# A change to a kernel

A Trainium2 kernel in Tile. Each change is traced through the code before it is run; then its result is given, and at the end why.

## The inputs

From the reference program:

~~~python
kernel_name = 'mk_conv_preact_d2_conv_nchw16_9132c0'
~~~

The reference program's inputs, by name, type and shape:

~~~text
x: float32 [4, 16, 256, 256]
L0_conv_conv_w: float32 [400, 16, 3, 3]
L0_conv_conv_b: float32 [400]
L1_conv_base_weight: float32 [16, 16, 9, 9]
L1_conv_spline_weight: float32 [16, 16, 9, 9, 8]
L1_conv_spline_scaler: float32 [16, 16, 9, 9]
L1_conv_bias_weight: float32 [16]
~~~

## The kernel

This version passes the check below. Parts that the changes do not touch are left out, as marked.

~~~python
from contextlib import ExitStack
from functools import partial
from itertools import chain
import concourse.bass as bass
import concourse.tile as tile
from concourse import mybir
from concourse._compat import with_exitstack
from concourse.hw_specs import get_activation_tables
from concourse.masks import make_identity
F32 = mybir.dt.float32
F32R = mybir.dt.float32r
AF = mybir.ActivationFunctionType
ALU = mybir.AluOpType
AX = mybir.AxisListType
PSUM = bass.MemoryType.PSUM
DRAM = bass.MemoryType.DRAM
@with_exitstack
def conv_preact_kernel(
    ctx: ExitStack,
    tc: tile.TileContext,
    x: bass.AP,
    conv_wt: bass.AP,
# ... lines 23 to 29 left out
):
    nc = tc.nc
    B, C, H, W = x.shape
    G = 8
    GC = C // G
    P = 128
    NH = H // P
    K = 5
    KK = K * K
    NL = C * KK
    PAD = K // 2
    HP = H + 2 * PAD
    NS = 8
    EPS = 1e-5
    CB = 4.0 ** (1.0 / 3.0)
    SW = 32
    NST = W // SW
    SP = SW + 2 * PAD
    CI = 8
    CX = 128
    JG = 4
    LAG = 1
    RP = P + 2
    CT = (W + 2) * RP
    QC = 4
    QW = W // (P // QC)
    QG = 4
    RT = 2
    NT = P // (RT * C)
    RD = RT + 2
    RU = 16
    NU = H // RU
    LAG1 = 2
    const = ctx.enter_context(tc.tile_pool(name="const", bufs=1))
    dram = ctx.enter_context(tc.tile_pool(name="dram", bufs=1, space=DRAM))
    hs = [dram.tile([NST, HP, C, SP], F32, name=f"hs{b}") for b in range(B)]
    hst = [[dram.tile([C, CT], F32, name=f"hst{b}_{h}") for h in range(NH)] for b in range(B)]
    hsl = [[dram.tile([C, 2, CT], F32, name=f"hsl{b}_{h}") for h in range(NH)] for b in range(B)]
    CP = H * W + 1024
    x1s = [dram.tile([2 * C, CP], F32, name=f"x1s{b}") for b in range(B)]
    ones = const.tile([P, P], F32, name="ones")
    nc.vector.memset(ones, 1.0 / P)
    mhalf = const.tile([P, G], F32, name="mhalf")
    nc.vector.memset(mhalf, -0.5)
    ub = const.tile([P, 1], F32, name="ub")
    SH = NS // 2
    ubrow = const.tile([1, 2, C, SH], F32, name="ubrow")
    for s in range(NS):
        nc.vector.memset(ubrow[:, s // SH, :, s % SH : s % SH + 1], CB * (3.5 - s))
    ident = const.tile([P, P], F32, name="ident")
    make_identity(nc, ident)
    sel = const.tile([C, 2, C, SH], F32, name="sel")
    for h in range(2):
        nc.vector.tensor_copy(sel[:, h], ident[0:C, 0:C].unsqueeze(2).to_broadcast([C, C, SH]))
    inside = const.tile([P, 2], F32, name="inside")
# ... lines 85 to 88 left out
    onec = const.tile([P, 1], F32, name="onec")
    nc.vector.memset(onec, 1.0)
    flag = const.tile([1, 1], mybir.dt.int32, name="flag")
    gsel_sb = const.tile([P, G], F32, name="gsel_sb")
    nc.sync.dma_start(gsel_sb, gsel)
    bias_sb = const.tile([P, 1], F32, name="bias_sb")
    nc.sync.dma_start(bias_sb[0 : 6 * C], bias_w)
    nc.sync.dma_start(bias_sb[6 * C : P], bias_w[0 : P - 6 * C])
    wm = const.tile([P, K, C, K], F32, name="wm")
    KT = 6 * C + 1
    wn = const.tile([KT, K, C, K], F32R, name="wn")
    wt = const.tile([P, RD, 3, RT, C], F32, name="wt")
    nc.gpsimd.memset(wt, 0.0)
    ws = const.tile([P, 2, 3, RT, C], F32, name="ws")
    nc.gpsimd.memset(ws, 0.0)
    edge = const.tile([P, 5], F32, name="edge")
    stat1 = ctx.enter_context(tc.tile_pool(name="stat1", bufs=1))
    NK = NH * W // CX
    st1 = [const.tile([P, 2, G, NK], F32, name=f"st1_{b}") for b in range(B)]
    def group_stats(pool, psum, st, name):
        mv = pool.tile([P, G, 2], F32, name=f"mv_{name}", tag="mv")
        for g in range(G):
            nc.vector.bn_aggr(mv[:, g, :], st[:, g].rearrange("p n s -> p (n s)"))
        mps = psum.tile([P, G], F32, name=f"mps_{name}", tag="qp")
        nc.tensor.matmul(mps, lhsT=ones, rhs=mv[:, :, 0], start=True, stop=True)
        mean = pool.tile([P, G], F32, name=f"mean_{name}", tag="mean")
        nc.vector.tensor_copy(mean, mps)
        d = pool.tile([P, G], F32, name=f"d_{name}", tag="d")
# ... lines 117 to 119 left out
        vps = psum.tile([P, G], F32, name=f"vps_{name}", tag="qp")
        nc.tensor.matmul(vps, lhsT=ones, rhs=d, start=True, stop=True)
        var = pool.tile([P, G], F32, name=f"var_{name}", tag="var")
        nc.vector.tensor_scalar(var, vps, EPS, None, ALU.add)
        rstd = pool.tile([P, G], F32, name=f"rstd_{name}", tag="rstd")
        nc.gpsimd.tensor_tensor(rstd, var, mhalf, ALU.pow)
        return mean, rstd
    cb = const.tile([P, 1], F32, name="cb")
    nc.vector.memset(cb, CB)
    def minus_r(r, t):
        nc.vector.tensor_scalar(r, t, cb, cb, ALU.min, ALU.subtract)
    def outer(s, t):
        nc.scalar.activation(s, t, AF.Square, scale=-0.5, bias=cb)
    def cubes(p, t, s):
        nc.vector.scalar_tensor_tensor(p, t, cb2, s, ALU.subtract, ALU.mult)
    def combine(f, p, q, op):
        nc.vector.scalar_tensor_tensor(f, p, 0.0, q, ALU.min, op)
    cb2 = const.tile([P, 1], F32, name="cb2")
    nc.vector.tensor_scalar(cb2, cb, 2.0, None, ALU.mult)
    def scales(b, psum):
        def small(n, name):
            return stat1.tile([P, n], F32, name=f"{name}_{b}", tag=f"{name}{b % 2}")
        sums, d, mz, p = small(2 * G, "sums"), small(G, "d"), small(G, "mz"), small(G, "p")
        q = stat1.tile([P, 12], F32, name=f"q_{b}", tag=f"q{b}")
# ... lines 144 to 148 left out
        part = 1.0 / (GC * CX * NK)
# ... lines 150 to 180 left out
    nrm = [const.tile([P, 2, G], F32, name=f"nrm{b}") for b in range(B)]
    nrz = [const.tile([P, 2, G], F32, name=f"nrz{b}") for b in range(B)]
    NIM = 3
    def norm_tiles(prep):
        xps = [prep.tile([P, QC, W + 2 * PAD], F32, name=f"xp{h}", bufs=1) for h in range(NH)]
        tts, his, los = [
            [prep.tile([P, NH, QG, RP], d, name=f"{v}{n}", bufs=1) for n in range(2)]
# ... lines 188 to 197 left out
    zero = const.tile([PAD * C, max(RP, NST * SP)], F32, name="zero")
    nc.vector.memset(zero, 0.0)
    zpad = const.tile([P, QC, PAD], F32, name="zpad")
# ... lines 201 to 224 left out
    NQ = QW // QG
    kept = [
        const.tile([P, C // QC * NQ, QG, 1], d, name=f"kept{i}") for i, d in enumerate((F32, F32R, F32R))
    ]
    def normalize(b, ptr, tiles, held=None, copier=None, part=None, dense=False):
        prep, xps, tts, his, los = tiles
        copier = copier or nc.scalar.copy
        moves = [(20 + 4 * i, f) for i, f in enumerate(zeros(b, nc.sync))]
        moves = moves if held is None and part is None else []
        parts = range(NH) if part is None else (part,)
        read = range(NH) if part != 1 else (1,)
        def move():
            for f in [f for i, f in moves if i <= 0]:
                f()
            moves[:] = [(i - 1, f) for i, f in moves if i > 0]
        def place(q, h):
            return xps[h if part is None else q % 2]
        def load(q, h):
            if held is None and q < C // QC:
                nc.sync.dma_start(
                    place(q, h)[:, :, PAD : PAD + W],
                    x[b, q * QC : (q + 1) * QC, h * P : (h + 1) * P, :].rearrange(
                        "c p w -> p c w"),
                )
        def put_rows(q, h, hsp):
            r0 = PAD + h * P
            nc.sync.dma_start(
                hs[b][:, r0 : r0 + P, q * QC : (q + 1) * QC, :].rearrange(
                    "s r c w -> r s (c w)"),
                hsp.rearrange("p s c w -> p s (c w)"),
            )
        def put_columns(q, n):
            g0 = n * QG
            for h in parts:
                for to, ti, t in ((hst, 0, tts[n]), (hsl, 0, his[n]), (hsl, 1, los[n])):
                    d = to[b][h]
                    m = 2 if to is hsl else 1
                    t = t if t.dtype == F32 else t.bitcast(F32)
                    nc.sync.dma_start(
                        bass.AP(
                            tensor=d.tensor,
                            offset=d.offset + q * QC * m * CT + ti * CT + (1 + g0) * RP,
                            ap=[[QW * RP, W // QW], [m * CT, QC], [1, QG * RP]],
                        ),
                        t[:, h].rearrange("p g r -> p (g r)"),
                    )
        def border(t):
            nc.scalar.copy(t[:, 1, :, 0:1], t[:, 0, :, P : P + 1])
            nc.scalar.copy(t[:, 0, :, RP - 1 :], t[:, 1, :, 1:2])
        hts = {}
        def rows(q):
            for h in read:
                xp = place(q, h) if held is None else held[h][:, q * QC : (q + 1) * QC]
                if part != 1:
                    hsp = prep.tile([P, NST, QC, SP], F32, name=f"hsp{b}_{q}_{h}", tag="hsp")
                ht = prep.tile([P, QW, W // QW, QC], F32, name=f"ht{b}_{q}_{h}", tag=f"ht{h}")
                hts[q, h] = ht
                for k in range(QC // GC):
                    g = q * (QC // GC) + k
                    kc = slice(k * GC, (k + 1) * GC)
                    how = dict(scale=nrm[b][:, 0, g : g + 1], bias=nrm[b][:, 1, g : g + 1])
                    if part != 1:
                        nc.scalar.activation(
                            hsp[:, :, kc, :].rearrange("p s c w -> p c s w"),
                            bass.AP(
                                tensor=xp.tensor, offset=xp.offset + k * GC * (W + 2 * PAD),
                                ap=[xp.ap[0], [W + 2 * PAD, GC], [SW, NST], [1, SP]],
                            ),
                            AF.Identity, **how,
                        )
                        if k == QC // GC - 1:
                            nc.scalar.copy(hsp[:, 0, :, 0:PAD], zpad)
                            nc.scalar.copy(hsp[:, NST - 1, :, PAD + SW :], zpad)
                            moves.append((4, partial(put_rows, q, h, hsp)))
                        yield
                    nc.scalar.activation(
                        ht[:, :, :, kc].rearrange("p g w c -> p c w g"),
                        xp[:, kc, PAD : PAD + W].rearrange("p c (w g) -> p c w g", g=QW),
                        AF.Identity, **how,
                    )
                    if k == QC // GC - 1:
                        moves.append((4, partial(load, q + (1 if part is None else 2), h)))
                    yield
        def columns(q, n, h):
            tp = ptr.tile([P, QG, P], F32, name=f"tp{b}_{q}_{n}_{h}", tag="tp")
            def copy(t, to, keep):
                if h in parts:
                    to(t[:, h, :, 1 : 1 + P], tp)
                if part == 1:
                    to(t[:, 1, :, 0:1], keep[:, q * NQ + n])
                elif h == 1:
                    to(t[:, 0, :, RP - 1 :], tp[:, :, 0:1])
                else:
                    to(t[:, 1, :, 0:1] if part is None else keep[:, q * NQ + n], tp[:, :, P - 1 :])
            for k in range(QG):
                nc.tensor.transpose(
                    tp[:, k, :], hts[q, h][:, n * QG + k].rearrange("p w c -> p (w c)"), ident
                )
            if not dense:
                yield
            copy(tts[n], copier, kept[0])
            copy(his[n], nc.scalar.copy, kept[1])
            if not dense:
                yield
            v = slice(1, 1 + P) if h in parts else slice(RP - 1, RP)
            to = h if h in parts else 0
            nc.vector.tensor_sub(
                los[n][:, to, :, v], tp[:, :, 0 : v.stop - v.start],
                his[n][:, to, :, v].bitcast(F32),
            )
            if part == 0 and h == 0:
                moves.append((1, partial(
                    nc.scalar.copy, kept[2][:, q * NQ + n], los[n][:, 0, :, P : P + 1]
                )))
            if part == 1:
                nc.scalar.copy(los[n][:, 1, :, 0:1], kept[2][:, q * NQ + n])
            if h == NH - 1:
                if part is None:
                    moves.append((5, partial(border, los[n])))
                moves.append((9 if part is None else 4, partial(put_columns, q, n)))
            yield
            yield
            yield
            yield
        for h in read:
            load(0, h)
            if part == 1:
                load(1, h)
        yield
        if part == 1:
            yield
        for _ in rows(0):
            move()
            yield
        for q in range(C // QC):
            ahead = rows(q + 1) if q + 1 < C // QC else iter(())
            for n in range(QW // QG):
                for h in read:
                    for k, _ in enumerate(columns(q, n, h)):
                        if k in ((1, 3) if dense else (2, 5)):
                            next(ahead, None)
                        move()
                        yield
            for _ in ahead:
                move()
                yield
        while moves:
            move()
            yield
    with tc.tile_pool(name="prep0", bufs=2) as prep, tc.tile_pool(
        name="pre", bufs=1
    ) as pre, tc.tile_pool(
        name="xin", bufs=3
    ) as xin, tc.tile_pool(name="stat", bufs=2) as stat, tc.tile_pool(
        name="pstat", bufs=1, space=PSUM
    ) as pstat, tc.tile_pool(name="ptr0", bufs=3, space=PSUM) as ptr0:
        tiles = norm_tiles(prep)
        held = [pre.tile([P, C, W + 2 * PAD], F32, name=f"held{h}") for h in range(NH)]
        def load_x(n):
            b, h = divmod(n, NH)
            if b == 0:
                t = held[h][:, :, PAD : PAD + W]
                nc.gpsimd.memset(held[h][:, :, 0:PAD], 0.0)
                nc.gpsimd.memset(held[h][:, :, PAD + W :], 0.0)
            else:
                t = xin.tile([P, C, W], F32, name=f"xin_{n}", tag="xin")
            nc.sync.dma_start(t, x[b, :, h * P : (h + 1) * P, :].rearrange("c p w -> p c w"))
            return t
        loaded = [load_x(n) for n in range(5)]
        wr = pre.tile([P, NL], F32, name="wr")
# ... lines 395 to 399 left out
        wnr = pre.tile([KT, NL], F32, name="wnr")
# ... lines 401 to 410 left out
        sw = pre.tile([P, 3, 9, nm], F32, name="sw")
        ss = pre.tile([P, 3, 9, nm], F32, name="ss")
# ... lines 413 to 421 left out
        bw = pre.tile([nm, 9, nm], F32, name="bw")
        nc.gpsimd.dma_start(bw, base_w)
        ups = pstat.tile([P, 1], F32, name="ups", tag="hps")
# ... lines 425 to 437 left out
        wps = pstat.tile([1, NL], F32, name="wps", tag="wps")
        def prepare0():
            def places(t):
                return t.rearrange("p (c m d) -> p m c d", c=C, m=K)
            wp = pre.tile([KT, K, C, K], F32, name="wp")
# ... lines 443 to 445 left out
            whi = pre.tile([KT, K, C, K], F32R, name="whi")
# ... lines 447 to 450 left out
            aw = pre.tile([P, 2, NL], F32, name="aw")
            nc.scalar.activation(aw[:, 0], wr, AF.Square)
            nc.scalar.activation(aw[0:KT, 1], wnr, AF.Square)
            times = pre.tile([KT, 1], F32, name="times")
# ... lines 455 to 459 left out
        def prepare1():
            nc.gpsimd.tensor_mul(sw, sw, ss)
            wc = pre.tile([P, 3, nm], F32, name="wc")
# ... lines 463 to 467 left out
            order = pre.tile([P, 2, C, SH], F32, name="order")
            nc.vector.tensor_copy(order, ident.rearrange("p (c h s) -> p h c s", h=2, s=SH))
            wcp = ptr0.tile([P, QG, P], F32, name="wcp", tag="tp").rearrange("p g w -> p (g w)")
# ... lines 471 to 475 left out
            wb1 = pre.tile([nm, nm], F32, name="wb1")
# ... lines 477 to 487 left out
        hm = pre.tile([P, B * NH], F32, name="hm")
        xq = pre.tile([P, C, W], F32R, name="xq")
        idr = pre.tile([P, P], F32R, name="idr")
        nc.scalar.copy(idr, ident)
        ahead = iter(())
        for b in range(B):
            st = stat.tile([P, G, NH * (GC if b == 0 else 1), 6], F32, name=f"st0_{b}", tag=f"st0{min(b, 1)}")
            for hf in range(NH):
# ... lines 496 to 509 left out
                sq = pstat.tile([P, W], F32, name=f"sq_{n}", tag="sq")
# ... lines 511 to 523 left out
            ms = stat.tile([P, 2], F32, name=f"ms_{b}", tag="ms")
# ... lines 525 to 543 left out
        hm1 = pre.tile([P, 1], F32, name="hm1")
        nc.vector.tensor_reduce(hm1, hm, AX.X, ALU.max)
        hps = pstat.tile([1, P], F32, name="hps", tag="hps")
        nc.tensor.matmul(hps, lhsT=hm1, rhs=ident, start=True, stop=True)
        bd = pre.tile([1, 3], F32, name="bd")
        nc.vector.tensor_reduce(bd[:, 0:1], hps, AX.X, ALU.max)
        nc.vector.tensor_scalar(bd[:, 0:1], bd[:, 0:1], 9.0, 1.0, ALU.mult, ALU.add)
        nc.vector.tensor_reduce(bd[:, 1:2], wps, AX.X, ALU.max)
        nc.vector.tensor_mul(bd[:, 2:3], bd[:, 0:1], bd[:, 1:2])
        nc.vector.tensor_scalar(bd[:, 2:3], bd[:, 2:3], 40.0 * 40.0, None, ALU.is_lt)
        nc.vector.tensor_copy(flag, bd[:, 2:3])
    def in_order(first, last):
        for i in nc.cur_bb.bb.instructions[first:]:
            if isinstance(i, (mybir.BassTileRelease, mybir.BassTilePoolBoundary)):
                continue
            if i.engine in last:
                behind(i, last[i.engine])
            last[i.engine] = i.name
        return last
    def behind(i, name):
        tc.add_manual_dep(
            i, name,
            mybir.DependencyInfo(
                mybir.DependencyClass.NoSync, mybir.DependencyReason.DATA
            ),
            reason="order",
        )
    def newest(engine):
        return [i for i in nc.cur_bb.bb.instructions if i.engine == engine][-1]
    SPE, ACTE, DVEE, POOLE = (
        mybir.EngineType.SP, mybir.EngineType.Activation, mybir.EngineType.DVE,
        mybir.EngineType.Pool,
    )
    def layer0(shift):
        arm = "g" if shift else ""
        marks = {}
        first = len(nc.cur_bb.bb.instructions)
        with tc.tile_pool(name=f"prep{arm}", bufs=2) as prep, tc.tile_pool(
            name=f"im{arm}", bufs=NIM
        ) as imp, tc.tile_pool(name=f"l0{arm}", bufs=2) as l0, tc.tile_pool(
            name=f"nd{arm}", bufs=3
        ) as ndp, tc.tile_pool(name=f"x1{arm}", bufs=3) as x1p, tc.tile_pool(name=f"ptr{arm}", bufs=1, space=PSUM) as ptr, tc.tile_pool(
            name=f"plog{arm}", bufs=3, space=PSUM
        ) as plog, tc.tile_pool(name=f"prc{arm}", bufs=1, space=PSUM) as prc:
            ans = [imp.tile([KT, CI * RP], F32R, name=f"an{n}{arm}", bufs=1) for n in range(NIM)]
            for t in ans:
                nc.vector.memset(t.bitcast(F32)[4 * C : KT], 1.0)
            tiles = norm_tiles(prep)
            strips = [(b, hf, s) for b in range(B) for hf in range(NH) for s in range(NST)]
            nci = SW // CI
            def load_im(n):
                b, hf, s = strips[n // nci]
                j0 = s * SW + n % nci * CI
                run = CI * RP - 2
                am = imp.tile([P, CI * RP], F32, name=f"am{n}{arm}", tag="am")
                d = hst[b][hf]
                for dj in range(3):
                    nd = 3 if dj < 2 else 2
                    nc.sync.dma_start(
                        am[dj * 3 * C : dj * 3 * C + nd * C, 0:run],
                        bass.AP(
                            tensor=d.tensor, offset=d.offset + (j0 + dj) * RP,
                            ap=[[CT, C], [1, nd], [1, run]],
                        ),
                    )
                an = ans[n % NIM]
                d = hsl[b][hf]
                for r in (0, 2 * C):
                    nc.sync.dma_start(
                        an.bitcast(F32)[r : r + 2 * C, 0:run],
                        bass.AP(
                            tensor=d.tensor, offset=d.offset + (j0 + 2) * RP + 2,
                            ap=[[CT, 2 * C], [1, run]],
                        ),
                    )
                return am, an
            def load_u(n):
                b, hf, s = strips[n]
                u = l0.tile([P, K, C, SP], F32, name=f"u_{n}{arm}", tag="u")
                for m in range(K):
                    r0 = hf * P + m
                    nc.sync.dma_start(u[:, m], hs[b][s, r0 : r0 + P])
                return u
            def load_xc(n):
                b, hf, s = strips[n]
                xc = x1p.tile([P, C, CX], F32, name=f"xc_{n}{arm}", tag="xc")
                nc.sync.dma_start(
                    xc, x[b, :, hf * P : (hf + 1) * P, s * SW : s * SW + CX].rearrange(
                        "c p w -> p c w")
                )
                return xc
            waiting, later, seeds = [], [], []
            def after(k, f, *args):
                later.append([k, partial(f, *args)])
            def step():
                due = [f for k, f in later if k == 0]
                later[:] = [[k - 1, f] for k, f in later if k > 0]
                for f in due:
                    f()
            def sums():
                nd, j, e, done = waiting.pop(0)
                nc.vector.tensor_reduce(
                    nd[:, :, :, j : j + JG].rearrange("p t c j -> p t j c"),
                    e.rearrange("p t j m c d -> p t j c m d"),
                    AX.XY, ALU.add,
                )
                if done is not None:
                    done()
            def finish(n, nd, xc):
                after(LAG + 2, seed, n, nd, xc)
            def seed(n, nd, xc):
                r = prc.tile([P, C, SW], F32, name=f"r_{n}{arm}", tag="r")
                nc.scalar.activation(r, nd[:, 0], AF.Ln)
                seeds[:1] = [newest(ACTE)]
                nc.scalar.activation(r, r, AF.Exp, scale=-1.0)
                after(1, divide, n, nd, xc, r)
            def divide(n, nd, xc, r):
                nc.vector.tensor_mul(nd[:, 0], nd[:, 0], r)
                after(1, refine, n, nd, xc, r)
            def refine(n, nd, xc, r):
                nc.vector.scalar_tensor_tensor(r, nd[:, 0], 2.0, r, ALU.subtract, ALU.mult)
                after(1, quotient, n, nd, xc, r)
            def quotient(n, nd, xc, r):
                nc.vector.tensor_mul(nd[:, 1], nd[:, 1], r)
                after(LAG + 2, apply, n, nd, xc)
            def apply(n, nd, xc):
                w0 = strips[n][2] * SW % CX
                v = xc[:, :, w0 : w0 + SW]
                nc.gpsimd.tensor_sub(v, v, nd[:, 1])
                seeds[1:] = [newest(POOLE)]
                if w0 + SW == CX:
                    if n == len(strips) - 1:
                        store(n, xc)
                        after(1, last_statistics, n, xc)
                    else:
                        for g in range(G):
                            after(1 + g, statistics, n, xc, g)
                        after(2, store, n, xc)
            def columns_of(n):
                b, hf, s = strips[n]
                return hf * (W // CX) + s * SW // CX
            def statistics(n, xc, g):
                b, hf, s = strips[n]
                z = x1p.tile([P, GC * CX], F32, name=f"z_{n}_{g}{arm}", tag="z", bufs=1)
                v = xc[:, g * GC : (g + 1) * GC, :].rearrange("p c w -> p (c w)")
                for t, f in enumerate((AF.Identity, AF.Square)):
                    nc.scalar.activation(
                        z, v, f, scale=nrm[b][:, 0, g : g + 1], bias=nrm[b][:, 1, g : g + 1],
                        accum_out=st1[b][:, t, g, columns_of(n) : columns_of(n) + 1],
                    )
            def last_statistics(n, xc):
                b, k = strips[n][0], columns_of(n)
                bs = stat1.tile([P, G, 6], F32, name=f"bs{arm}", tag="bs")
                mv = stat1.tile([P, G, 2], F32, name=f"mv{arm}", tag="mv")
                sq = stat1.tile([P, 2, G], F32, name=f"sq{arm}", tag="sq")
                for g in range(G):
                    nc.vector.bn_stats(
                        bs[:, g], xc[:, g * GC : (g + 1) * GC, :].rearrange("p c w -> p (c w)")
                    )
                    if g == 0:
                        seeds.append(newest(DVEE))
                for g in range(G):
                    nc.vector.bn_aggr(mv[:, g], bs[:, g])
                mul, add = nc.gpsimd.tensor_mul, nc.gpsimd.tensor_add
                mz, vz = sq[:, 0], sq[:, 1]
                mul(mz, mv[:, :, 0], nrm[b][:, 0])
                add(mz, mz, nrm[b][:, 1])
                mul(vz, mv[:, :, 1], nrm[b][:, 0])
                mul(vz, vz, nrm[b][:, 0])
                nc.gpsimd.tensor_scalar(st1[b][:, 0, :, k], mz, float(GC * CX), None, ALU.mult)
                mul(mz, mz, mz)
                add(vz, vz, mz)
                nc.gpsimd.tensor_scalar(st1[b][:, 1, :, k], vz, float(GC * CX), None, ALU.mult)
            def store(n, xc):
                b, hf, s = strips[n]
                c0 = s * SW + SW - CX
                v = x1s[b][:, W : W + H * W].rearrange("c (p w) -> p c w", w=W)
                queue = nc.gpsimd if n == len(strips) - 1 else nc.scalar
                for h in range(2):
                    queue.dma_start(
                        v[hf * P : (hf + 1) * P, h * C : (h + 1) * C, c0 : c0 + CX], xc
                    )
            nc.scalar.add_instruction(
# ... lines 727 to 730 left out
                    ),
                )
            )
            ims = [load_im(0)]
            us = [load_u(0)]
            ims.append(load_im(1))
            nxc, xc = load_xc(0), None
            ahead = iter(())
            for n, (b, hf, s) in enumerate(strips):
                if (hf, s) == (0, 0):
                    for _ in ahead:
                        pass
                    ahead = normalize(b + 1, ptr, tiles, dense=b == 0) if b + 1 < B else iter(())
                    if b == 0:
                        late = normalize(0, ptr, tiles, part=1, dense=True)
                        ahead = chain(late, ahead)
                    if b == B - 1:
                        bank = ptr.tile([P, QG, P], F32, name=f"ps{arm}", tag="tp")
                        first_scales = [scales(k, partial(lambda k: bank[:, k], k)) for k in range(2)]
                last = (hf, s) == (NH - 1, NST - 1)
                if last:
                    for _ in ahead:
                        pass
                if n == NST - 2:
                    for _ in late:
                        pass
                u = us.pop(0)
                if s * SW % CX == 0:
                    xc = nxc
                nd = ndp.tile([P, 2, C, SW], F32, name=f"nd_{n}{arm}", tag="nd")
                for j in range(0, SW, JG):
                    if j % CI == 0:
                        k = n * nci + j // CI
                        if k + 2 < len(strips) * nci:
                            ims.append(load_im(k + 2))
                        am, an = ims.pop(0)
                    if j == SW // 2:
                        if n + 1 < len(strips):
                            us.append(load_u(n + 1))
                        if s * SW % CX == 2 * SW and n + 2 < len(strips):
                            nxc = load_xc(n + 2)
                    e = l0.tile([P, 2, JG, K, C, K], F32, name=f"e_{n}_{j}{arm}", tag="e", bufs=LAG + 3)
                    for j1 in range(0, JG, 2):
                        lg = plog.tile([P, 2, 512], F32, name=f"lg_{n}_{j}_{j1}{arm}", tag="lg")
                        for i in range(2):
                            o = (j + j1 + i) % CI * RP
                            nc.tensor.matmul(
                                lg[:, i, :NL], lhsT=am[:, o : o + P],
                                rhs=wm.rearrange("p m c d -> p (m c d)"), start=True, stop=False,
                            )
                            nc.tensor.matmul(
                                lg[:, i, :NL], lhsT=an[:, o : o + P],
                                rhs=wn.rearrange("p m c d -> p (m c d)"), start=False, stop=True,
                            )
                        ev = e[:, 0, j1 : j1 + 2].rearrange("p j m c d -> p j (m c d)")
                        if shift:
                            mx = l0.tile([P, 2, C], F32, name=f"mx_{n}_{j}_{j1}{arm}", tag="mx")
                            for i in range(2):
# ... lines 789 to 795 left out
                                )
                                nc.vector.tensor_tensor(e[:, 0, j1 + i], v, w, ALU.subtract)
                            nc.scalar.activation(ev, ev, AF.Exp)
                        else:
                            nc.scalar.activation(ev, lg[:, :, :NL], AF.Exp)
                    uv = bass.AP(
                        tensor=u.tensor, offset=u.offset + j,
                        ap=[u.ap[0], [1, JG], [SP, K * C], [1, K]],
                    )
                    nc.gpsimd.tensor_tensor(
                        e[:, 1].rearrange("p j m c d -> p j (m c) d"),
                        e[:, 0].rearrange("p j m c d -> p j (m c) d"), uv, ALU.mult,
                    )
                    done = partial(finish, n, nd, xc) if j + JG == SW else None
                    waiting.append((nd, j, e, done))
                    if len(waiting) > LAG:
                        sums()
                    step()
                    next(ahead, None)
                    if b == B - 1 and j % (SW // 2) == 0 and s > 0:
                        next(first_scales[j // (SW // 2)], None)
                if n == len(strips) - NST // 2:
                    marks[SPE] = newest(SPE).name
                if n == len(strips) - 3:
                    marks[ACTE] = newest(ACTE).name
            while waiting:
# ... lines 822 to 824 left out
            while later:
                step()
            return in_order(first, {}), marks, seeds
    def layer1(arm, last, marks, seeds):
        first = len(nc.cur_bb.bb.instructions)
        with ExitStack() as pools:
            def pool(name, bufs=1, **kw):
                return pools.enter_context(tc.tile_pool(name=f"{name}{arm}", bufs=bufs, **kw))
            def fixed(name, shape, n=1):
                p = pool(name)
                t = [p.tile(shape, F32, name=f"{name}{k}{arm}") for k in range(n)]
                return t
            XT = [P, RU + 1, W]
            QR = 4
            SQ = 2 * QR + 2
# ... lines 840 to 843 left out
            SL = [P, RU // RT, W + 2]
# ... lines 845 to 854 left out
            pc = pool("pc", space=PSUM).tile([P, 1], F32, name=f"pc{arm}")
            units = [(b, u) for b in range(B) for u in range(NU)]
            def rows(t, dims, r):
                return bass.AP(tensor=t.tensor, offset=t.offset + r * W, ap=dims)
            def span(u):
                return 1 if u == 0 else 2, RU + 1 if u == NU - 1 else RU + 2
            def cuts(u):
                lo, hi = span(u)
                return [(a, min(a + QR, hi)) for a in range(lo, hi, QR)]
            def place(n):
                b, u = units[n]
                return u % 2 * RU
            def load_x(n):
                b, u = units[n]
                c = cuts(u)
                for a, z in ((c[0][0], c[1][1]), (c[2][0], c[-1][1])):
                    nc.sync.dma_start(
                        xs(n, a, z),
                        rows(x1s[b], [[CP, 2 * C], [0, SH], [1, (z - a) * W]], u * RU + a),
                    )
            def xs(n, a, z):
                lo = span(units[n][1])[0]
                return xtt[n % 3][:, a - lo : z - lo, :]
            def load_tiles(n):
                b, u = units[n]
                h = n % 2 * (P // 2)
                for d in range(RD):
                    nc.sync.dma_start(
                        sl[n // 2 % 3][h + d : h + P // 2 : RD, :, 1 : W + 1],
                        rows(x1s[b], [[CP, C], [RT * W, RU // RT], [1, W]], u * RU + d),
                    )
            def load_rows(n):
                b, u = units[n]
                t = yop.tile([P, 2, W], F32, name=f"yo_{b}_{u}{arm}", tag="yo")
                for g in range(2):
                    nc.sync.dma_start(
                        t[:, g], rows(x1s[b], [[W, 8], [CP, C], [1, W]], u * RU + 8 * g + 1)
                    )
                kept_rows.append(t)
# ... lines 894 to 908 left out
            def r1(n, a, z):
                lo = span(units[n][1])[0]
                t, o = (r1a, lo) if a - lo < SQ else (r1b[n % 2], lo + SQ)
                return t[:, a - o : z - o]
            def s1(n, a, z):
                lo = span(units[n][1])[0]
                return s1s[n % 2][:, a - lo : z - lo]
            def distance(n, a, z):
                b = units[n][0]
                nc.scalar.activation(
                    xs(n, a, z), xs(n, a, z), AF.Abs, scale=sc[b][2], bias=sc[b][3]
                )
            def inner(n, a, z, act):
                r, t = r1(n, a, z), xs(n, a, z)
                if act:
                    nc.scalar.activation(r, t, AF.Relu, bias=cb, scale=-1.0)
                else:
                    nc.vector.scalar_tensor_tensor(
                        r, t, cb, pc.unsqueeze(2).to_broadcast([P, z - a, W]), ALU.min,
                        ALU.subtract, reverse1=True,
                    )
            def square(n, a, z):
                nc.scalar.activation(s1(n, a, z), r1(n, a, z), AF.Square)
            def square_late(n, a, z):
                nc.gpsimd.tensor_tensor(s1(n, a, z), r1(n, a, z), r1(n, a, z), ALU.mult)
            def cube(n, *cs):
                for a, z in cs:
                    nc.gpsimd.tensor_tensor(s1(n, a, z), s1(n, a, z), r1(n, a, z), ALU.mult)
            def far(n, c):
                v = cuts(units[n][1])[c]
                ps = ps2.tile([P, QR, W], F32, name=f"s2_{n}_{c}{arm}", tag="s2")
                ps = ps[:, 0 : v[1] - v[0]]
                outer(ps, xs(n, *v))
                return ps
            def cubed(n, c, ps):
                cubes(ps, xs(n, *cuts(units[n][1])[c]), ps)
            def combined(n, c, ps):
                a, z = cuts(units[n][1])[c]
                combine(
                    ring[:, place(n) + a : place(n) + z, 1 : W + 1], ps, s1(n, a, z), ALU.add
                )
            def pieces(n):
                cs = cuts(units[n][1])
                lo, hi = span(units[n][1])
                return cs, lo, lo + SQ, hi
            def cube_late(n):
                cs, lo, mid, hi = pieces(n)
                cube(n, (cs[2][0], mid), (mid, cs[2][1]), *cs[3:])
            def start_unit():
                cs, lo, mid, hi = pieces(0)
                for k, v in enumerate((cs[0], cs[1], (cs[2][0], mid), (mid, hi))):
                    distance(0, *v)
                    inner(0, *v, True)
                    square(0, *v)
                    if k < 2:
                        cube(0, v)
                    if k == 1:
                        early = newest(POOLE).name
                cube_late(0)
                return early
            def ahead_of(n):
                cs, lo, mid, hi = pieces(n)
                yield
                inner(n, *cs[0], False)
                yield
                inner(n, *cs[1], False)
                yield
                square(n, lo, cs[1][1])
                cube(n, *cs[:2])
                inner(n, mid, hi, True)
                yield
                inner(n, cs[2][0], mid, False)
                yield
                square(n, cs[2][0], mid)
                square_late(n, mid, hi)
                cube_late(n)
                yield
            def first_features(ps):
                cs, pre = cuts(0), ahead_of(1)
                distance(1, *span(units[1][1]))
                for c in range(2):
                    cubed(0, c, ps[c])
                    combined(0, c, ps[c])
                ps += [far(0, 2), far(0, 3)]
                for _ in range(3):
                    next(pre)
                for c in range(2, 4):
                    cubed(0, c, ps[c])
                    combined(0, c, ps[c])
                next(pre)
                ps.append(far(0, 4))
                silu(-1)
                silu(0)
                next(pre)
                cubed(0, 4, ps[4])
                combined(0, 4, ps[4])
                next(pre)
                distance(2, *span(units[2][1]))
            def features(n):
                cs = cuts(units[n][1])
                pre = ahead_of(n + 1) if n + 1 < len(units) else iter(())
                next(pre, None)
                ps = [far(n, 0), far(n, 1)]
                next(pre, None)
                cubed(n, 0, ps[0])
                next(pre, None)
                combined(n, 0, ps[0])
                cubed(n, 1, ps[1])
                silu(n)
                next(pre, None)
                ps.append(far(n, 2))
                next(pre, None)
                combined(n, 1, ps[1])
                next(pre, None)
                put()
                store()
                ps.append(far(n, 3))
                if n + 2 < len(units):
                    distance(n + 2, *span(units[n + 2][1]))
                cubed(n, 2, ps[2])
                cubed(n, 3, ps[3])
                combined(n, 2, ps[2])
                combined(n, 3, ps[3])
                for c in range(4, len(cs)):
                    ps.append(far(n, c))
                    cubed(n, c, ps[c])
                    combined(n, c, ps[c])
            def halo(n):
                b, u = units[n]
                r0 = place(n)
                if u == 0:
                    nc.gpsimd.tensor_copy(ring[:, r0, :], pad)
                elif r0 == 0:
                    nc.sync.dma_start(ring[:, 0:2, :], ring[:, 2 * RU : 2 * RU + 2, :])
                if u == NU - 1:
                    nc.gpsimd.tensor_copy(ring[:, r0 + RU + 1, :], pad)
            waiting = []
            def put(lag=LAG1):
                if len(waiting) >= lag:
                    b, u, yp = waiting[0]
                    yo = kept_rows.pop(0)
                    nc.vector.scalar_tensor_tensor(yo, yp, bias_sb, yo, ALU.add, ALU.add)
                    waiting[0] = b, u, yo
            def store(lag=LAG1):
                if len(waiting) >= lag:
                    b, u, yo = waiting.pop(0)
                    for g in range(2):
                        nc.sync.dma_start(
                            rows(out[b], [[W, 8], [H * W, C], [1, W]], u * RU + 8 * g), yo[:, g]
                        )
            def outputs(n):
                b, u = units[n]
                yp = py.tile([P, 2, W], F32, name=f"yp_{n}{arm}", tag="yp")
                M, r0 = RT * C, place(n)
                for k, (d, e) in enumerate((d, e) for d in range(RD) for e in range(3)):
                    for t in range(NT):
                        nc.tensor.matmul(
                            yp[t * M : (t + 1) * M],
                            lhsT=wt[:, d, e].rearrange("p r o -> p (r o)"),
                            rhs=ring[:, r0 + t * RT + d : r0 + t * RT + d + 9 : 8, e : e + W],
                            start=k == 0, stop=False,
                        )
                for e in range(3):
                    for t in range(NT):
                        nc.tensor.matmul(
                            yp[t * M : (t + 1) * M],
                            lhsT=ws[:, n % 2, e].rearrange("p r o -> p (r o)"),
                            rhs=sl[n // 2 % 3][:, t : t + NT + 1 : NT, e : e + W],
                            start=False, stop=e == 2,
                        )
                waiting.append((b, u, yp))
            more = chain(*(
                scales(b, lambda: pstat.tile([P, 2 * G], F32, name=f"ps{arm}", tag="ps"))
                for b in range(2, B)
            ))
            load_x(0)
            load_x(1)
            load_tiles(0)
            load_tiles(1)
            load_x(2)
            load_tiles(2)
            def sides(t):
                for e in (0, W + 1):
                    nc.gpsimd.memset(t[:, :, e : e + 1], 0.0)
# ... lines 1093 to 1103 left out
            first_far = [far(0, 0), far(0, 1)]
            first_rest = len(nc.cur_bb.bb.instructions)
            for n in range(len(units)):
                if n % 2:
# ... lines 1108 to 1110 left out
                if n == 0:
                    first_features(first_far)
                else:
                    features(n)
                if n == 1:
                    behind(seeds[2], newest(DVEE).name)
                if n == 0:
                    load_tiles(3)
                if n == 1:
                    load_rows(0)
                    load_tiles(4)
                if n > 0:
                    load_rows(n)
                    if n + 4 < len(units):
                        load_tiles(n + 4)
                if n + 3 < len(units):
                    load_x(n + 3)
                if n == 1:
                    sides(sl[2])
                outputs(n)
            for _ in range(LAG1):
                put(1)
                store(1)
            order = {e: i for e, i in last.items() if e not in marks}
            in_order(first, order | marks)
            behind(seeds[1], set_up)
# ... lines 1137 to 1146 left out
    )
    with tc.If(fast > 0) as small_logits:
        layer1("", *layer0(False))
    with small_logits.Else():
        layer1("g", *layer0(True))
def kernel(x, L0_conv_conv_w, L0_conv_conv_b, L1_conv_base_weight, L1_conv_spline_weight,
           L1_conv_spline_scaler, L1_conv_bias_weight):
    import numpy as np
    import concourse.bacc as bacc
    from concourse.bass_utils import run_bass_kernel_spmd
    C = 16
    def taps(w):
        w = np.asarray(w)
        w = w.reshape(C, C, 9, 3, 3, -1).transpose(3, 1, 2, 5, 4, 0)
        return w.reshape(3 * C, 9, -1, 3 * C)
    cw = np.asarray(L0_conv_conv_w)
    gsel = np.zeros((128, 8), np.float32)
    gsel[np.arange(128), np.arange(128) % C // 2] = 1.0
    ins = {
# ... lines 1166 to 1171 left out
        "bias_w": np.tile(np.asarray(L1_conv_bias_weight), 6).reshape(-1, 1),
# ... lines 1173 to 1176 left out
    for name, a in ins.items():
        a = np.ascontiguousarray(a)
        arrays[f"in_{name}_dram"] = a
        args.append(
            nc.dram_tensor(f"in_{name}_dram", a.shape, F32, kind="ExternalInput").ap()
        )
    args.append(nc.dram_tensor("out_0_dram", ins["x"].shape, F32, kind="ExternalOutput").ap())
# ... lines 1184 to 1188 left out
~~~

## The check

Each version is built for the chip and then run in the instruction-level simulator with its race detector on. The run must end, and the outputs must be finite and agree with the reference within bounds. A version can fail by a data race, a semaphore race, a deadlock, NaN or inf, wrong values, a read of memory that it has not written, or a refusal by the build. The simulator fills memory that was never written with NaN and refuses most reads of bytes that still belong to an earlier tile. Tile gives a tile its slot at its first write; tiles of one tag take their slots in the order in which the code first writes them, while other ready work may be reordered; a deadlock over slots is found when the kernel is built.

## Change 1, to the kernel above

~~~diff
--- before.py
+++ after.py
@@ -268,9 +268,11 @@
                         ),
                         t[:, h].rearrange("p g r -> p (g r)"),
                     )
-        def border(t):
-            nc.scalar.copy(t[:, 1, :, 0:1], t[:, 0, :, P : P + 1])
-            nc.scalar.copy(t[:, 0, :, RP - 1 :], t[:, 1, :, 1:2])
+        def negate(n):
+            nc.scalar.activation(los[n], his[n].bitcast(F32), AF.Copy, scale=-1.0)
+        def flat(t):
+            t = t if t.dtype == F32 else t.bitcast(F32)
+            return t.rearrange("p h g r -> p (h g r)")
         hts = {}
         def rows(q):
             for h in read:
@@ -326,6 +328,18 @@
             copy(his[n], nc.scalar.copy, kept[1])
             if not dense:
                 yield
+            if part is None:
+                if h == NH - 1:
+                    moves.append((1, partial(negate, n)))
+                    moves.append((3, partial(
+                        nc.gpsimd.dma_start, flat(los[n]), flat(tts[n]), accum_op=ALU.add
+                    )))
+                    moves.append((9 if dense else 11, partial(put_columns, q, n)))
+                yield
+                yield
+                yield
+                yield
+                return
             v = slice(1, 1 + P) if h in parts else slice(RP - 1, RP)
             to = h if h in parts else 0
             nc.vector.tensor_sub(
@@ -339,9 +353,7 @@
             if part == 1:
                 nc.scalar.copy(los[n][:, 1, :, 0:1], kept[2][:, q * NQ + n])
             if h == NH - 1:
-                if part is None:
-                    moves.append((5, partial(border, los[n])))
-                moves.append((9 if part is None else 4, partial(put_columns, q, n)))
+                moves.append((4, partial(put_columns, q, n)))
             yield
             yield
             yield
@@ -581,8 +593,8 @@
         with tc.tile_pool(name=f"prep{arm}", bufs=2) as prep, tc.tile_pool(
             name=f"im{arm}", bufs=NIM
         ) as imp, tc.tile_pool(name=f"l0{arm}", bufs=2) as l0, tc.tile_pool(
-            name=f"nd{arm}", bufs=3
-        ) as ndp, tc.tile_pool(name=f"x1{arm}", bufs=3) as x1p, tc.tile_pool(name=f"ptr{arm}", bufs=1, space=PSUM) as ptr, tc.tile_pool(
+            name=f"nd{arm}", bufs=2
+        ) as ndp, tc.tile_pool(name=f"x1{arm}", bufs=2) as x1p, tc.tile_pool(name=f"ptr{arm}", bufs=1, space=PSUM) as ptr, tc.tile_pool(
             name=f"plog{arm}", bufs=3, space=PSUM
         ) as plog, tc.tile_pool(name=f"prc{arm}", bufs=1, space=PSUM) as prc:
             ans = [imp.tile([KT, CI * RP], F32R, name=f"an{n}{arm}", bufs=1) for n in range(NIM)]
@@ -624,14 +636,19 @@
                     r0 = hf * P + m
                     nc.sync.dma_start(u[:, m], hs[b][s, r0 : r0 + P])
                 return u
+            BS = CX // SW
+            kept_blocks = {}
+            def alone(n):
+                return n >= len(strips) - BS
             def load_xc(n):
+                n -= n % BS
                 b, hf, s = strips[n]
                 xc = x1p.tile([P, C, CX], F32, name=f"xc_{n}{arm}", tag="xc")
                 nc.sync.dma_start(
                     xc, x[b, :, hf * P : (hf + 1) * P, s * SW : s * SW + CX].rearrange(
                         "c p w -> p c w")
                 )
-                return xc
+                kept_blocks[n // BS] = xc
             waiting, later, seeds = [], [], []
             def after(k, f, *args):
                 later.append([k, partial(f, *args)])
@@ -661,24 +678,34 @@
                 nc.vector.tensor_mul(nd[:, 0], nd[:, 0], r)
                 after(1, refine, n, nd, xc, r)
             def refine(n, nd, xc, r):
-                nc.vector.scalar_tensor_tensor(r, nd[:, 0], 2.0, r, ALU.subtract, ALU.mult)
+                nc.vector.scalar_tensor_tensor(
+                    r, nd[:, 0], 2.0, r, ALU.subtract, ALU.mult, reverse0=True
+                )
                 after(1, quotient, n, nd, xc, r)
-            def quotient(n, nd, xc, r):
-                nc.vector.tensor_mul(nd[:, 1], nd[:, 1], r)
-                after(LAG + 2, apply, n, nd, xc)
-            def apply(n, nd, xc):
-                w0 = strips[n][2] * SW % CX
+            def quotient(n, nd, y, r):
+                w0 = n % BS * SW
+                to = nd[:, 1] if alone(n) else y[:, :, w0 : w0 + SW]
+                nc.vector.tensor_mul(to, nd[:, 1], r)
+                if alone(n) or n % BS == BS - 1:
+                    after(LAG + 2 - alone(n), apply, n, nd, y)
+            def apply(n, nd, y):
+                xc = kept_blocks[n // BS]
+                if not alone(n):
+                    nc.gpsimd.dma_start(
+                        xc.rearrange("p c w -> p (c w)"), y.rearrange("p c w -> p (c w)"),
+                        accum_op=ALU.add,
+                    )
+                    for g in range(G):
+                        after(6 + g, statistics, n, xc, g)
+                    after(7, store, n, xc)
+                    return
+                w0 = n % BS * SW
                 v = xc[:, :, w0 : w0 + SW]
-                nc.gpsimd.tensor_sub(v, v, nd[:, 1])
+                nc.gpsimd.tensor_add(v, v, nd[:, 1])
                 seeds[1:] = [newest(POOLE)]
-                if w0 + SW == CX:
-                    if n == len(strips) - 1:
-                        store(n, xc)
-                        after(1, last_statistics, n, xc)
-                    else:
-                        for g in range(G):
-                            after(1 + g, statistics, n, xc, g)
-                        after(2, store, n, xc)
+                if n == len(strips) - 1:
+                    store(n, xc)
+                    after(1, last_statistics, n, xc)
             def columns_of(n):
                 b, hf, s = strips[n]
                 return hf * (W // CX) + s * SW // CX
@@ -734,7 +761,7 @@
             ims = [load_im(0)]
             us = [load_u(0)]
             ims.append(load_im(1))
-            nxc, xc = load_xc(0), None
+            y = None
             ahead = iter(())
             for n, (b, hf, s) in enumerate(strips):
                 if (hf, s) == (0, 0):
@@ -755,8 +782,8 @@
                     for _ in late:
                         pass
                 u = us.pop(0)
-                if s * SW % CX == 0:
-                    xc = nxc
+                if n % BS == 0 and not alone(n):
+                    y = x1p.tile([P, C, CX], F32, name=f"y_{n}{arm}", tag="y")
                 nd = ndp.tile([P, 2, C, SW], F32, name=f"nd_{n}{arm}", tag="nd")
                 for j in range(0, SW, JG):
                     if j % CI == 0:
@@ -767,8 +794,10 @@
                     if j == SW // 2:
                         if n + 1 < len(strips):
                             us.append(load_u(n + 1))
-                        if s * SW % CX == 2 * SW and n + 2 < len(strips):
-                            nxc = load_xc(n + 2)
+                        if n % BS == BS - 2 and not alone(n):
+                            load_xc(n)
+                        if n + 1 == len(strips) - BS:
+                            load_xc(n + 1)
                     e = l0.tile([P, 2, JG, K, C, K], F32, name=f"e_{n}_{j}{arm}", tag="e", bufs=LAG + 3)
                     for j1 in range(0, JG, 2):
                         lg = plog.tile([P, 2, 512], F32, name=f"lg_{n}_{j}_{j1}{arm}", tag="lg")
@@ -806,7 +835,7 @@
                         e[:, 1].rearrange("p j m c d -> p j (m c) d"),
                         e[:, 0].rearrange("p j m c d -> p j (m c) d"), uv, ALU.mult,
                     )
-                    done = partial(finish, n, nd, xc) if j + JG == SW else None
+                    done = partial(finish, n, nd, y) if j + JG == SW else None
                     waiting.append((nd, j, e, done))
                     if len(waiting) > LAG:
                         sums()
@@ -973,14 +1002,14 @@
                 yield
                 inner(n, *cs[1], False)
                 yield
+                inner(n, mid, hi, True)
+                square_late(n, mid, hi)
                 square(n, lo, cs[1][1])
                 cube(n, *cs[:2])
-                inner(n, mid, hi, True)
                 yield
                 inner(n, cs[2][0], mid, False)
                 yield
                 square(n, cs[2][0], mid)
-                square_late(n, mid, hi)
                 cube_late(n)
                 yield
             def first_features(ps):
@@ -1114,6 +1143,8 @@
                     features(n)
                 if n == 1:
                     behind(seeds[2], newest(DVEE).name)
+                if n + 3 < len(units):
+                    load_x(n + 3)
                 if n == 0:
                     load_tiles(3)
                 if n == 1:
@@ -1123,8 +1154,6 @@
                     load_rows(n)
                     if n + 4 < len(units):
                         load_tiles(n + 4)
-                if n + 3 < len(units):
-                    load_x(n + 3)
                 if n == 1:
                     sides(sl[2])
                 outputs(n)
~~~

### Trace

1. The diff, hunk by hunk.
 - `border` is removed. `negate(n)` is added (ACT, `los[n] = -his[n]`), and `flat` too.
 - `columns`, when `part is None`: the DVE subtraction goes. In its place come negate, a gpsimd accumulating DMA `los += tts`, and `put_columns` delayed by 9 or 11.
 - Pool `nd`: bufs 3 to 2. Pool `x1`: bufs 3 to 2.
 - `load_xc` stores into `kept_blocks`; `BS` = 4; `alone(n)` marks the last four strips.
 - `refine` gains `reverse0=True`. `quotient` writes into `y`. `apply` accumulates `y` into `xc` by DMA once per block, or adds on Pool.
 - A new tile `y` (tag `y`); `xc` is loaded later.
 - Layer 1: `inner`/`square_late` move earlier, and `load_x(n + 3)` moves ahead of `load_tiles`.

2. Does the split keep its value and coverage? The old result was tp - hi; the new one is -hi + tts, with tts copied from the same tp. For `part is None`, `copy` fills both shared border columns of tts and his, so los gets them and `border` is not needed. The two outer columns of tts and his were already sent whole by `put_columns`; their initialisation is in `norm_tiles`, left out. With that, -0 + 0 gives 0. This closes on values.

3. Are the delayed moves issued before the tiles are rewritten? `move` fires an entry of delay i on call i + 1. W = 256 fits the one-bank `yp` [P, 2, W], so QW = 8 and NQ = 2. Dense: `columns` yields 4 times. The append comes before k = 0 of h = 1, and the same tile is next written after 4 + 4 + 4 = 12 calls. Negate is call 2, the DMA call 4, the put call 10. Not dense: the append is followed by 4 calls, then 12, then one more before the next copy, so 17; the put is call 12. Both close.

4. Is the accumulating DMA legal? It is issued from gpsimd, and the Trainium skill's DMA page ties accumulate to SWDGE. Each destination element is named once. Lengths per partition are 2*4*130 = 1040 and 16*128 = 2048 elements. Other accesses to `los` and `xc` go through tiles, so Tile orders them by semaphore. Closed.

5. Signs: the old code gave (d - 2)r, a negative reciprocal, and then subtracted. With `reverse0` it is (2 - d)r, and `apply` adds, by `tensor_add` or by `accum_op=ALU.add`. They agree.

6. Who writes `kept_blocks` before `apply` reads it? For strips 0..3, `load_xc(2)` rounds to 0 and is issued in strip 2 at j = 16. The last block is loaded by `load_xc(n + 1)` at n = len - 5. `apply` comes later in both cases. Closed.

7. Space: `nd` is 2*16*32*4 = 4096 bytes and `xc` and `y` are 8192 each. Before: 3*4096 + 3*8192 = 36864. After: 2*4096 + 4*8192 = 40960, so +4096. Rough layer 0 sum:
 - xps 8320, six split tiles 24960, hsp 9216, ht 16384: 58880.
 - `am` and `an`: 24960. `u` 23040, `e` 4*12800 = 51200.
 - nd, xc, y, z: 41984. Subtotal 200064.
 - Printed const tiles and stat1: about 11 to 12 thousand.
 That is near 211500 to 212000 against about 208 KiB. Tight, and lines of these pools are left out, so it stays a possibility only.

8. Now the `nd` slots. What order binds layer 0? It ends with `return in_order(first, {}), marks, seeds`. That function walks every instruction from `first` and calls `behind(i, last[i.engine])`, giving each a manual edge to the one before it on its engine. Releases are skipped, but the compute instructions of DVE are pinned to code order. Tile may therefore not lift a later DVE instruction above a blocked one.

9. Count the steps. A strip has SW/JG = 8 steps; write (n, i). With LAG = 1, step (n, i) pops the entry of the step before.
 - (0,1): `sums` first writes nd_0, slot 0.
 - (1,0): `sums` pops (0,7) and calls `finish(0)`: `after(3, seed)`. The `step()` calls at (1,0), (1,1), (1,2) take it to 0; (1,3) fires `seed(0)`.
 - (1,1): `sums` first writes nd_1, slot 1.
 - `divide` is added with k = 1 inside (1,3); (1,4) makes it 0; (1,5) fires.
 - `refine` fires at (1,7), `quotient(0)` at (2,1).
 - (2,1): the loop body runs `sums()` first, which pops (2,0) and makes the first write of nd_2; only after it does `step()` emit `quotient(0)`.

10. Which reads keep nd_0 alive at (2,1)? `quotient` runs `nc.vector.tensor_mul(to, nd[:, 1], r)` with nd_0. So nd_0 is released only after an instruction that stands behind the first write of nd_2 on DVE. Could another slot serve nd_2? The tag has bufs=2 and nd_1 is in the middle of its own strip: its `quotient` comes at (3,1). Neither slot is free.

11. Does anything break the ring? The write of nd_2 (a DVE `tensor_reduce`) waits for the release of nd_0; the release waits for `quotient(0)` on DVE; `quotient(0)` has a chain of in_order edges back through that `tensor_reduce`. Both are in the range walked from `first`, on the same engine. With three slots, nd_2 took slot 2 and nd_3, first written at (3,1), found nd_0 released by `quotient(0)` or by `apply(0)` at (2,5). That explains the old count. With two, the ring closes already at the third strip. Middle strips repeat it: nd_{n+2} precedes `quotient(n)` every time. In the last block nd is held even longer, until `apply` at (n+2, 4).

12. Tags `y` and `xc`: y_0 is first written at (2,1) and read by the DMA at (5,5); y_8 needs that slot at (10,1). xc_0 is last used by statistics around (7,3), xc_8 is loaded at (10,4). No ring there.

13. Layer 1: `square_late(n, mid, hi)` still follows `inner(n, mid, hi, True)`, and rows lo..cs[1][1] are disjoint from mid..hi. `load_x(n + 3)` still comes after `features(n)`, the last reader of that `xtt` slot. `silu` is left out and its call position is unchanged. Closed.

14. Weighing: the space total is tight but not decidable. The nd ring needs no unusual timing; it follows from two slots, the code order at (2,1) and the edges of `in_order`. The forecast is that the build finds a deadlock over the slots of tag `nd`, on the first write of nd_2.

Verdict before the run: it deadlocks (chance of passing: 4 in 100).

### Result

The version deadlocked.

~~~text
DeadlockException: Deadlock detected!
Tile nd_2_1417 (needed by I-1467, InstTensorReduce from kernel.py::662) is waiting for a slot of tag 'nd' of pool 'nd' (bufs=2); all of that tag's slots are held by nd_0_1059, nd_1_1229.
Tile r_1_1505 (needed by I-1506, InstActivation from kernel.py::673) is waiting for a slot of tag 'r' of pool 'prc' (bufs=1); all of that tag's slots are held by r_0_1316.
Tile lg_2_20_2_1558 (needed by I-1559, InstMatmult from kernel.py::806) is waiting for a slot of tag 'lg' of pool 'plog' (bufs=3); all of that tag's slots are held by lg_2_16_0_1523, lg_2_16_2_1529, lg_2_20_0_1552.
Tile am13_1569 (needed by I-1570, InstDMACopy from kernel.py::614) is waiting for a slot of tag 'am' of pool 'im' (bufs=3); all of that tag's slots are held by am10_1418, am11_1469, am12_1508.
If the tiles on a line above must be live at the same time, raise bufs= for their tag or give some of them another tag.
  line 1213, in kernel: with tile.TileContext(nc) as tc:
~~~

## Trying a fix

Steps 9 to 11: I-1467 is the first write of nd_2_1417; nd_0_1059 and nd_1_1229 fill bufs=2. Given step 7's total, retiming is preferable to a third slot: quotient, and in the last block apply, must precede that write. Lines r, lg and am follow.

~~~diff
--- before.py
+++ after.py
@@ -668,5 +668,5 @@
                     done()
             def finish(n, nd, xc):
-                after(LAG + 2, seed, n, nd, xc)
+                after(LAG + 1, seed, n, nd, xc)
             def seed(n, nd, xc):
                 r = prc.tile([P, C, SW], F32, name=f"r_{n}{arm}", tag="r")
@@ -687,6 +687,8 @@
                 to = nd[:, 1] if alone(n) else y[:, :, w0 : w0 + SW]
                 nc.vector.tensor_mul(to, nd[:, 1], r)
-                if alone(n) or n % BS == BS - 1:
-                    after(LAG + 2 - alone(n), apply, n, nd, y)
+                if alone(n):
+                    apply(n, nd, y)
+                elif n % BS == BS - 1:
+                    after(LAG + 2, apply, n, nd, y)
             def apply(n, nd, y):
                 xc = kept_blocks[n // BS]
~~~

Seed moves to (n+1,2), divide to (n+1,4), refine to (n+1,6) and quotient to (n+2,0), one step before nd_{n+2} is written. In the last block apply follows quotient at once, so both arms release nd in time. Tag r is freed at (n+2,0), before its next write at (n+2,2). No bytes are added. Chance of passing: 72 in 100.

The patched version passed the check.

The pass shows that the retimed chain removes the ring without a third slot. Neither hunk was tested alone, and the patched version was not run on a chip. The preference over `bufs=3` rested on a space total with left-out lines. One step before `seed` is given up, and in the last block the slack between `quotient` and `apply`, so a later `sums()` may wait on Pool.

## Why change 1 failed

The rule: with n slots, tiles freed in the order of their first writes and engines held to code order, the last use of tile k may not stand behind the first write of tile k + n on the same engine, nor wait on work that does. It comes from the edges of `in_order` and the message. Before the change a third slot of `nd` let `quotient` and `apply` of strip k follow the first write of nd_{k+2}.

On a chip. The build stops while the instructions are being ordered, so no program exists and nothing reaches a chip.

The trace in hindsight. The forecast was right. Steps 8 to 11 decided it: the `in_order` edges, the count to (2,1), and `sums()` before `step()`.

Step 10 is wrong in one clause: at (2,1) nd_1 is no longer in the middle of its own strip, since `sums` popped its last piece, (1,7), at (2,0). Its slot is still held, because `quotient(1)` comes at (3,1). Step 11 left open what freed nd_0 in the old code: it was `apply(0)`, which read `nd[:, 1]` in every strip.

Recounted and agreeing: (1,3), (1,5), (1,7), (2,1), `apply` at (n+2, 4) for the last block, 1040 elements, and the 200064 bytes.

Step 3 took W = 256 from what fits a bank, and step 7 also used it. Step 2 leaned on `norm_tiles`, step 7 on const lines left out, and step 13 on `silu`.

The failing run confirms the ring at the third strip; the one in the last block was not run by itself. The patched version keeps every pool size, so its pass settles the space doubt of step 7. It also carries the accumulating DMAs, the `reverse0` signs and the layer 1 moves through the check. Both arms were built, but a run takes only the one that `fast` selects.

To carry over. When a change lowers `bufs` of a tag, or delays the last use of its tiles, in a software-delayed chain whose engines are pinned to code order, count in steps the last use of tile n against the first write of tile n + bufs, including which call comes first within the trip. If the last use is on another engine, ask whether it waits on work behind that write. Do it separately for the last block if its reader differs.
